# A change to a kernel

A Trainium2 kernel in raw Bass. Each change is traced through the code before it is run; then its result is given, and at the end why.

## The inputs

The reference program's inputs, by name, type and shape:

~~~text
x: float32 [64, 64, 256]
ctx_1024: float32 [64, 256, 256]
L0_xattn_Wq: float32 [256, 1024]
L0_xattn_bq: float32 [1024]
L0_xattn_Wk: float32 [256, 1024]
L0_xattn_bk: float32 [1024]
L0_xattn_Wv: float32 [256, 1024]
L0_xattn_bv: float32 [1024]
L0_xattn_Wo: float32 [1024, 256]
L0_xattn_bo: float32 [256]
L0_xattn_ln_gamma: float32 [256]
L0_xattn_ln_beta: float32 [256]
L0_attn_Wq: float32 [256, 256]
L0_attn_bq: float32 [256]
L0_attn_Wk: float32 [256, 256]
L0_attn_bk: float32 [256]
L0_attn_Wv: float32 [256, 256]
L0_attn_bv: float32 [256]
L0_attn_Wo: float32 [256, 256]
L0_attn_bo: float32 [256]
L0_ffn_Wg: float32 [256, 8]
L0_ffn_Ws1: float32 [256, 512]
L0_ffn_Ws3: float32 [256, 512]
L0_ffn_Ws2: float32 [512, 256]
L0_ffn_We1: float32 [8, 256, 512]
L0_ffn_We3: float32 [8, 256, 512]
L0_ffn_We2: float32 [8, 512, 256]
~~~

## The kernel

This version passes the check below. Parts that the changes do not touch are left out, as marked.

~~~python
from collections import namedtuple
from contextlib import ExitStack
import numpy as np
import concourse.bass as bass
from concourse import mybir
F32 = mybir.dt.float32
F32R = mybir.dt.float32r
I32 = mybir.dt.int32
U32 = mybir.dt.uint32
ALU = mybir.AluOpType
ACT = mybir.ActivationFunctionType
AX_X = mybir.AxisListType.X
P = 128
D = 256
DC = D // P
# ... lines 16 to 19 left out
HEADS = 16
DK = 64
EPS = 1e-5
GB = 4
GROUPS = BATCH // GB
GT = GB * SQ
TILES = GT // P
HALF = HEADS // 2
PAIRS = HALF // 2
# ... lines 29 to 38 stand in the diff
Ahead = namedtuple("Ahead", "load pool act dve pe")
class Region:
    def __init__(self, nc, start, size):
        self.nc, self.at, self.end = nc, start, start + size
    def take(self, name, shape, dt=F32):
        at, size = self.at, -(-4 * int(np.prod(shape[1:])) // 32) * 32
# ... lines 45 to 52 left out
        self.before, n = {}, 0
# ... lines 54 to 66 left out
class Group:
    def __init__(self, at, kind):
        self.at, self.kind = at, kind
        self.cur = kind in (0, 1, GROUPS - 1)
        self.next = kind in (-1, 0, 1)
# ... lines 72 to 79 left out
def ring_order(kind):
    g = Group(None, kind)
    out = []
    if kind == -1:
        out.append(("xT",))
        out += [("q", 1, m) for m in range(2)]
        out.append(("ctxT", 0))
        out += [("fold", 1, h) for h in range(HALF)]
        out += [("ctxT", b) for b in range(1, GB)]
        return out
    for s in range(STEPS):
        half, b = divmod(s, GB)
        if kind == 0 and s == 0:
            out.append(("qbk0",))
        if kind == 0 and s < 2:
            out.append(("wk", s))
        if half == 1 and g.next:
            out.append(("ctxT", b))
        if s == 6 and g.next:
            out.append(("xT",))
        if b == 2 and (g.cur if half else g.prev):
            out += [("v", half, j) for j in range(2)]
        if b == 2 and (g.next if half else g.cur):
            out += [("q", half, m) for m in range(2)]
        if b == 3:
            folds = g.next if half else g.cur
            if g.cur if half else g.prev:
                out.append(("o", half))
            if folds:
                out += [("fold", half, h) for h in range(HALF)]
            if g.cur:
                out += [("pc", s, c) for c in range(DC)]
            if s == 7 and g.next:
                out.append(("qbk",))
        elif (g.cur if s >= 2 else g.prev):
            out += [("pc", s, c) for c in range(DC)]
        if (g.cur if s >= 1 else g.prev):
            out += [("pt", s, k) for k in range(KC)]
    return out
# ... lines 119 to 130 stand in the diff
    if key[:2] in PAIR_BANKS and len(key) == 3:
        return PAIR_BANKS[key[:2]][key[2]]
    return SINGLE_BANKS[key[0]][key[1] if len(key) > 1 else 0]
def cross_attention(nc, ctx, t, x1_dram, ident, early, late, scores_banks, ring, following):
    sb = late.take
    def sem(name):
        return ctx.enter_context(nc.semaphore(name))
    wq_hi = early.take("wq_hi", [P, DC, HEADS * DK], F32R)
    wq_lo = early.take("wq_lo", [P, DC, HEADS * DK], F32R)
    wk_hi = early.take("wk_hi", [P, HALF, D], F32R)
    wk_lo = early.take("wk_lo", [P, HALF, D], F32R)
    wv = sb("wv", [P, DC, HEADS * DK])
    wo = sb("wo", [P, HALF, D])
    bq = sb("bq", [P, HALF])
    bv = sb("bv", [P, HALF])
    wqb = sb("wqb", [P, DC + 1, HEADS])
    wqb_hi = sb("wqb_hi", [P, DC, HEADS], F32R)
    wqb_lo = sb("wqb_lo", [P, DC, HEADS], F32R)
    qbk = sb("qbk", [P, GB, HALF])
# ... lines 150 to 153 left out
    inverse = sb("inverse", [P, PAIRS])
    ctx_raw = early.take("ctx_raw", [P, GB, KC, D])
    ctx_hi = sb("ctx_hi", [P, GB, KC, D], F32R)
    ctx_lo = sb("ctx_lo", [P, GB, KC, D], F32R)
    ctxT_hi = sb("ctxT_hi", [P, GB, DC, SK], F32R)
    ctxT_lo = sb("ctxT_lo", [P, GB, DC, SK], F32R)
# ... lines 160 to 169 left out
    q_hi = early.take("q_hi", [P, PAIRS, GT], F32R)
    q_lo = early.take("q_lo", [P, PAIRS, GT], F32R)
    qk_hi = sb("qk_hi", [P, DC, GB, HALF, SQ], F32R)
    qk_lo = sb("qk_lo", [P, DC, GB, HALF, SQ], F32R)
    probs = sb("probs", [P, 2, PAIRS, SK])
    peak = sb("peak", [P, 2, PAIRS])
    top = sb("top", [P, 2, PAIRS])
    nbias = sb("nbias", [P, 2, PAIRS])
    rsum = sb("rsum", [P, 2, PAIRS])
    rinv = sb("rinv", [P, 2, PAIRS])
    pT_hi = sb("pT_hi", [P, KC, HALF * SQ], F32R)
    pT_lo = sb("pT_lo", [P, KC, HALF * SQ], F32R)
    pc = sb("pc", [P, DC, HALF, GT])
    oT = sb("oT", [P, HALF, GT])
    wstage = pc[:, :, :, :].rearrange("p c h n -> p (c h n)")
    wk_raw = wstage[:, 0:2048].rearrange("p (c n) -> p c n", c=DC)
    wq_raw = wstage[:, 2048:4096].rearrange("p (c n) -> p c n", c=DC)
    biases = oT[:, :, :].rearrange("p h n -> p (h n)").rearrange("p (i n) -> p i n", i=2)
    products = probs[:, :, :, :].rearrange("p s i k -> p s (i k)")
    scores = scores_banks[:, :, :].rearrange("p (s i) n -> p s i n", s=2)
    wq_in = [sem(f"wq_in{i}") for i in range(2)]
    wk_in = [sem(f"wk_in{i}") for i in range(2)]
# ... lines 192 to 198 stand in the diff
    pool_setup = sem("pool_setup")
    setup_hi = sem("setup_hi")
    setup_lo = sem("setup_lo")
    setup_T = sem("setup_T")
    ctx_in = [sem(f"ctx_in{b}") for b in range(GB)]
    x_loaded = sem("x_loaded")
    x_reloaded = sem("x_reloaded")
    filled = [sem(f"filled{k}") for k in range(BANKS_USED)]
    freed = [sem(f"freed{k}") for k in range(BANKS_USED)]
    hi_done = sem("hi_done")
    scores_done = sem("scores_done")
    peak_done = sem("peak_done")
    rinv_done = sem("rinv_done")
    exp_done = sem("exp_done")
    probs_done = sem("probs_done")
    probs_pool = sem("probs_pool")
# ... lines 215 to 217 left out
    ln_done = sem("ln_done")
    resid_done = sem("resid_done")
    tail_stats = sem("tail_stats")
    tail_rstd = sem("tail_rstd")
# ... lines 222 to 232 stand in the diff
    hi_turns = Turns(lambda kind: [key for key in ring_order(kind) if key[0] in SPLIT], -1, GROUPS)
    def bank_at(k):
        return ring[:, k, :] if k < RING else scores_banks[:, k - RING, :]
    def place(g, key, groups_on=0):
# ... lines 237 to 249 left out
        at = (id(eng), semaphores is filled, k)
# ... lines 251 to 258 left out
    def wait_freed(eng, g, key, groups_on=0):
        k, count = place(g, key, groups_on)
        reach(eng, g, freed, k, count)
# ... lines 262 to 271 left out
    def weights_spent(eng, g):
        wait_filled(eng, g, ("fold", 0, HALF - 1), GROUPS - 1 - g.at)
        eng.wait_ge(ctx_split, GB * GROUPS)
    def ring_idle(eng):
        for k in range(BANKS_USED):
# ... lines 277 to 280 left out
    def sync(sp):
        def load_ctx(g, b):
            gn = g.at + 1
            sp.dma_start(ctx_raw[:, b], ctx_tiles[gn * GB + b]
                         if isinstance(gn, int) else
                         ctx_tiles[bass.ds(gn * GB + b, 1)].rearrange("a p k d -> p (a k) d")
# ... lines 287 to 289 left out
        def load_w(name, raw, half, done):
            cols = slice(half * HALF * DK, (half + 1) * HALF * DK)
            sp.dma_start(raw[:, :, cols], t[name][:, cols].rearrange("(c p) n -> p c n", p=P)).then_inc(done[half], 16)
        sp.dma_start(x_in[:, :, :], x_ap(x_tiles, 0)).then_inc(x_loaded, 16)
# ... lines 294 to 300 stand in the diff
        sp.sem_inc(x1_stored, 16)
        for g in turns(sp):
            if g.kind == -1:
                load_ctx(g, 0)
                for b in range(1, GB):
# ... lines 306 to 309 left out
                for tile, name in ((bo, "bo"), (gamma, "ln_gamma"), (beta, "ln_beta")):
                    sp.dma_start(tile[:, :], t[f"L0_xattn_{name}"].partition_broadcast(P)).then_inc(small_in, 16)
                sp.dma_start(wv[:, :, :], t["L0_xattn_Wv"].rearrange("(c p) n -> p c n", p=P)).then_inc(small_in, 16)
                sp.dma_start(wo[:, :, :], t["L0_xattn_Wo"].rearrange("(m p) n -> p m n", p=P)).then_inc(small_in, 16)
                continue
            if g.next:
                sp.wait_ge(ln_done, g.at + 1)
# ... lines 317 to 323 stand in the diff
                sp.dma_start(x_again[:, :, :], x_ap(x_tiles, g.at - 1)).then_inc(x_reloaded, 16)
                if g.kind == GROUPS:
                    for k in range(2, 4):
# ... lines 327 to 336 left out
    def gpsimd(pool):
        nc.gpsimd.memset(ident[:, :], 0.0).then_inc(pool_step, 1)
        nc.gpsimd.memset(power[:, :], -0.5).then_inc(pool_setup, 1)
        nc.gpsimd.memset(inverse[:, :], -1.0).then_inc(pool_setup, 1)
        pool.wait_ge(pool_step, 1)
        nc.gpsimd.affine_select(out=ident[:, :], in_=ident[:, :], compare_op=ALU.not_equal, fill=1.0,
                                base=0, pattern=[[-1, P]], channel_multiplier=1).then_inc(pool_setup, 1)
        pool.wait_ge(pool_setup, 3)
        def split_ctx(g, b, groups_on=0):
            n = g.at + groups_on
# ... lines 347 to 355 stand in the diff
            pool.wait_ge(ready, nth)
            nc.gpsimd.tensor_tensor(rstd[:, which, :], mv[:, which, :, 1], power[:, :],
# ... lines 358 to 393 stand in the diff
                    split_ctx(g, b)
                continue
            if g.kind == GROUPS:
# ... lines 397 to 404 left out
            for s in range(STEPS):
                if s == 4 and g.prev:
                    rsqrt(g, 1, tail_stats, tail_rstd, g.at)
                if s == 4 and g.next:
                    rsqrt(g, 0, ln_stats, ln_rstd, g.at + 2)
                if s in POOL_STEPS:
# ... lines 411 to 413 left out
                if s >= 6 and g.next:
                    split_ctx(g, s - 6)
    def scalar(act):
        def wq_upper(half):
            act.wait_ge(wq_in[half], 16)
            cols = slice(half * HALF * DK, (half + 1) * HALF * DK)
# ... lines 420 to 428 left out
        def ctx_upper(g, b):
            bank, _ = wait_filled(act, g, ("ctxT", b))
            upper(g, None, ctxT_hi[:, b], bank.rearrange("p (c n) -> p c n", c=DC))
        def wk_upper(g, i):
            bank, _ = wait_filled(act, g, ("wk", i))
            pair = PAIRS + 2 * i
            upper(g, None, wk_hi[:, pair:pair + 2, :], bank.rearrange("p (i n) -> p i n", i=2))
        def xT_upper(g):
            bank, _ = wait_filled(act, g, ("xT",))
            upper(g, None, xT_hi[:, :, :], bank.rearrange("p (c n) -> p c n", c=DC))
        def q_upper(g, half, m):
            bank, _ = wait_filled(act, g, ("q", half, m))
            target = 1 - half
            for i in range(2):
                pair = target * PAIRS + 2 * m + i
# ... lines 444 to 446 left out
        def fold_upper(g, half, h):
            bank, _ = wait_filled(act, g, ("fold", half, h))
            upper(g, None, qk_hi[:, :, :, h, :], bank.rearrange("p (c b q) -> p c b q", c=DC, b=GB))
        def pT_upper(g, s, k):
            bank, _ = wait_filled(act, g, ("pt", s, k))
            upper(g, None, pT_hi[:, k, :], bank)
        def exps(g, s):
            act.wait_ge(peak_done, STEPS * g.at + s + 1)
            for p in range(PAIRS):
                nc.scalar.activation(probs[:, s % 2, p, :], scores[:, s % 2, p // 2, (p % 2) * SK:(p % 2 + 1) * SK],
                                     ACT.Exp, bias=nbias[:, s % 2, p:p + 1], scale=SCALE,
                                     accum_out=rsum[:, s % 2, p:p + 1]).then_inc(exp_done, 1)
        def copy_pc(g, s, c):
            at = slice((s + 2) % GB * SQ, ((s + 2) % GB + 1) * SQ)
            bank, free = wait_filled(act, g, ("pc", s, c))
            nc.scalar.activation(pc[:, c, :, at], bank.rearrange("p (h q) -> p h q", h=HALF),
                                 ACT.Identity).then_inc(free, 1)
        for g in turns(act):
            if g.kind == -1:
# ... lines 466 to 472 left out
                for h in range(HALF):
                    fold_upper(g, 1, h)
                for b in range(1, GB):
# ... lines 476 to 478 left out
            for s in range(STEPS):
                half, b = divmod(s, GB)
                if half == 1 and g.next:
                    ctx_upper(g, b)
                if s == 6 and g.next:
                    xT_upper(g)
                if b == 2 and (g.cur if half else g.prev):
                    bank, free = wait_filled(act, g, ("v", half, 0))
                    for i in range(2):
                        pair = (1 - half) * PAIRS + i
# ... lines 489 to 495 stand in the diff
                if g.kind == 0 and s == 2:
                    act.wait_ge(wq_lo_done, 2)
                    act.wait_ge(wqb_done, 1)
                if b == 2 and (g.next if half else g.cur):
                    for m in range(2):
                        q_upper(g, half, m)
                if b == 3:
                    folds = g.next if half else g.cur
                    if folds:
                        for h in range(HALF):
                            fold_upper(g, half, h)
                    if g.cur:
                        for c in range(DC):
                            copy_pc(g, s, c)
                elif (g.cur if s >= 2 else g.prev):
                    for c in range(DC):
                        copy_pc(g, s, c)
# ... lines 513 to 519 stand in the diff
    def vector(dve):
        chain = [None, 0]
        per = {}
        def link(ins):
# ... lines 524 to 526 left out
        def wq_lower(half):
            dve.wait_ge(wq_hi_done, half + 1)
            cols = slice(half * HALF * DK, (half + 1) * HALF * DK)
# ... lines 530 to 535 left out
        def ctx_lower(g, b):
            lower(g, ("ctxT", b), ctxT_lo[:, b], ctxT_hi[:, b], lambda x: x.rearrange("p (c n) -> p c n", c=DC))
        def wk_lower(g, i):
            pairs = slice(PAIRS + 2 * i, PAIRS + 2 * i + 2)
            lower(g, ("wk", i), wk_lo[:, pairs, :], wk_hi[:, pairs, :], lambda x: x.rearrange("p (i n) -> p i n", i=2))
        def xT_lower(g):
            lower(g, ("xT",), xT_lo[:, :, :], xT_hi[:, :, :], lambda x: x.rearrange("p (c n) -> p c n", c=DC))
        def q_lower(g, half, m):
# ... lines 544 to 546 left out
            for i in range(2):
                pair = target * PAIRS + 2 * m + i
                last = nc.vector.scalar_tensor_tensor(
                    out=q_lo[:, 2 * m + i, :], in0=ring[:, k, i * GT:(i + 1) * GT], scalar=bq[:, pair:pair + 1],
                    in1=q_hi[:, 2 * m + i, :], op0=ALU.add, op1=ALU.subtract)
            last.then_inc(freed[k], 1)
        def fold_lower(g, half, h):
            lower(g, ("fold", half, h), qk_lo[:, :, :, h, :], qk_hi[:, :, :, h, :],
                  lambda x: x.rearrange("p (c b q) -> p c b q", c=DC, b=GB))
        def pT_lower(g, s, k):
            lower(g, ("pt", s, k), pT_lo[:, k, :], pT_hi[:, k, :], lambda x: x)
        def peaks(g, s):
            dve.wait_ge(scores_done, STEPS * g.at + s + 1)
            link(nc.vector.tensor_reduce(peak[:, s % 2, :],
                                         scores[:, s % 2, :, :].rearrange("p j (i k) -> p (j i) k", i=2), AX_X, ALU.max))
            constant = qbk[:, s % GB, s // GB * PAIRS:(s // GB + 1) * PAIRS]
            link(nc.vector.scalar_tensor_tensor(out=top[:, s % 2, :], in0=peak[:, s % 2, :], scalar=SCALE,
                                                in1=constant, op0=ALU.mult, op1=ALU.add))
# ... lines 565 to 572 stand in the diff
                                         AX_X, ALU.add))
        def keep_qbk(g, key=("qbk",)):
            bank, free = wait_filled(dve, g, key)
            for i in range(2):
                rows = slice(i * SQ, (i + 1) * SQ)
                for hp in range(2):
                    last = nc.vector.scalar_tensor_tensor(
                        out=qbk[hp * SQ:(hp + 1) * SQ, i:GB:2, :],
                        in0=bank[rows, 0:TILES * HEADS].rearrange("p (n m e) -> p n m e", n=TILES, e=2)[:, :, :, hp],
                        scalar=SCALE,
                        in1=wqb[rows, DC, :].rearrange("p (m e) -> p m e", e=2)[:, :, hp].unsqueeze(1)
                        .broadcast_to([SQ, TILES, HALF]),
                        op0=ALU.mult, op1=ALU.add)
            last.then_inc(free, 1)
        def normalise(g, s):
            dve.wait_ge(exp_done, PAIRS * (STEPS * g.at + s + 1))
            link(nc.vector.reciprocal(rinv[:, s % 2, :], rsum[:, s % 2, :]))
            nc.vector.tensor_tensor(probs[:, s % 2], probs[:, s % 2],
                                    rinv[:, s % 2, :].unsqueeze(2).broadcast_to([P, PAIRS, SK]),
                                    ALU.mult).then_inc(probs_done, 1)
        def add_o(g, half, out):
            bank, free = wait_filled(dve, g, ("o", half))
            nc.vector.tensor_tensor(out[:, :, :], bank.rearrange("p (n d) -> p n d", n=TILES), resid[:, :, :],
                                    ALU.add).then_inc(free, 1)
        def ln_stats_of(src, which, ready):
            for n in range(TILES):
                last = nc.vector.bn_stats(stats[:, which, n, :], src[:, n, :])
                if n + 1 < TILES:
# ... lines 601 to 607 stand in the diff
                    last.then_inc(dve_step, 1)
                    chain[1] += 1
            link(last)
            nc.vector.tensor_scalar(mv[:, which, :, 1], mv[:, which, :, 1], EPS, None,
                                    ALU.add).then_inc(ready, 1)
        def ln_apply(src, out, which):
            for n in range(TILES):
                last = nc.vector.tensor_scalar(out[:, n, :], src[:, n, :], mv[:, which, n, 0:1],
                                               rstd[:, which, n:n + 1], ALU.subtract, ALU.mult)
# ... lines 617 to 620 left out
        def both(fn, linked=False):
# ... lines 622 to 629 left out
        def add_beta(g):
            dve.wait_ge(x_reloaded, 16 * g.at)
            both(lambda n: nc.vector.tensor_tensor(x_again[:, n, :], x_again[:, n, :], beta[:, :], ALU.add),
                 linked=True)
        for g in turns(dve):
            if g.kind == -1:
# ... lines 636 to 655 left out
                for h in range(HALF):
                    fold_lower(g, 1, h)
                for b in range(1, GB):
# ... lines 659 to 664 left out
            elif g.kind == 1:
                start = total + chain[1]
                per["loop"] = per_loop = LINKS_PER_GROUP
                chain[:] = [start + (g.at - 1) * per_loop, 0]
            elif g.kind == GROUPS - 1:
                assert chain[1] == per["loop"], chain[1]
                chain[:] = [start + (GROUPS - 2) * per["loop"], 0]
            for s in range(STEPS):
                half, b = divmod(s, GB)
                if s == 0 and g.kind == 0:
                    dve.wait_ge(wqb_done, 1)
                    keep_qbk(g, ("qbk0",))
                    wait_freed(dve, g, ("qbk0",))
                    dve.wait_ge(small_in, 16 * 6)
                elif s == 0 and g.cur:
                    wait_freed(dve, g, ("qbk",), -1)
                if g.cur:
# ... lines 682 to 684 left out
                if half == 1 and g.next:
                    ctx_lower(g, b)
                if s == 6 and g.next:
                    xT_lower(g)
                if b == 2 and (g.cur if half else g.prev):
                    bank, free = wait_filled(dve, g, ("v", half, 1))
                    for i in range(2):
                        pair = (1 - half) * PAIRS + 2 + i
                        last = nc.vector.tensor_scalar(oT[:, pair, :], bank[:, i * GT:(i + 1) * GT],
                                                       bv[:, pair:pair + 1], None, ALU.add)
# ... lines 695 to 699 left out
                if b == 3:
                    folds = g.next if half else g.cur
                    if s == 7 and g.cur:
# ... lines 703 to 707 left out
                    if folds:
                        for h in range(HALF):
                            fold_lower(g, half, h)
                    if s == 7 and g.next:
                        keep_qbk(g)
                if b == 2 and (g.next if half else g.cur):
                    for m in range(2):
                        q_lower(g, half, m)
                if s == 6 and g.prev:
                    both(lambda n: nc.vector.scalar_tensor_tensor(
                        out=z[:, n, :], in0=z[:, n, :], scalar=mv[:, 1, n, 0:1], in1=gamma[:, :],
                        op0=ALU.subtract, op1=ALU.mult), linked=True)
                    both(lambda n: nc.vector.scalar_tensor_tensor(
                        out=z[:, n, :], in0=z[:, n, :], scalar=rstd[:, 1, n:n + 1], in1=x_again[:, n, :],
                        op0=ALU.mult, op1=ALU.add)).then_inc(tail_done, 1)
# ... lines 723 to 725 left out
                if s == 4 and g.next:
# ... lines 727 to 732 left out
                if s == 5 and g.next:
                    dve.wait_ge(ln_rstd, g.at + 2)
                    dve.wait_ge(resid_done, g.at + 1)
                    wait_filled(dve, g, ("xT",), -1)
                    ln_apply(x_in, xln, 0).then_inc(ln_done, 1)
                if (g.cur if s >= 1 else g.prev):
# ... lines 739 to 742 left out
                if g.cur and s not in POOL_STEPS:
                    normalise(g, s)
                if s == 4 and g.cur:
# ... lines 746 to 748 left out
                    both(lambda n: nc.vector.tensor_tensor(resid[:, n, :], xln[:, n, :], bo[:, :], ALU.add)
                         ).then_inc(resid_done, 1)
    def tensor(pe):
# ... lines 752 to 765 left out
        def do_scores(g, s):
            half, b = divmod(s, GB)
            if half == 0:
                wait_freed(pe, g, ("ctxT", b), -1)
# ... lines 770 to 777 stand in the diff
                        if half == 0:
                            wait_freed(pe, g, ("fold", 1, h), -1)
                        else:
                            wait_freed(pe, g, ("fold", 0, h))
# ... lines 782 to 785 left out
        def do_ctxT(g, b):
            pe.wait_ge(ctx_in[b], 16 * (g.at + 2))
            bank, done = bank_for(pe, g, ("ctxT", b))
# ... lines 789 to 791 left out
                    last = nc.tensor.transpose(bank[:, at:at + P], ctx_raw[:, b, k, c * P:(c + 1) * P], ident[:, :])
            last.then_inc(done, 1)
        def do_fold(g, half, pairs):
            target = 1 - half
# ... lines 796 to 803 stand in the diff
                        for e, (bank, done) in enumerate(to):
                            rows = slice(e * DK, (e + 1) * DK)
                            ins = nc.tensor.matmul(bank[:, c * GT:(c + 1) * GT],
                                                   w[rows, target * PAIRS + p, c * P:(c + 1) * P], v[rows, p, :],
# ... lines 808 to 810 left out
        def do_pc(g, s, parts=range(DC)):
            b = (s + 2) % GB
            if s == 0:
                for k in range(KC):
                    wait_freed(pe, g, ("pt", STEPS - 1, k), -1)
            else:
                for k in range(KC):
                    wait_freed(pe, g, ("pt", s - 1, k))
            if s >= 2:
                pe.wait_ge(ctx_split, GB * g.at + b + 1)
            for c in parts:
                bank, done = bank_for(pe, g, ("pc", s, c))
                at = slice(c * P, (c + 1) * P)
# ... lines 824 to 833 stand in the diff
                    last = nc.tensor.transpose(bank[:, p * P:(p + 1) * P],
                                               probs[:, (s - 1) % 2, p, k * P:(k + 1) * P], ident[:, :])
                last.then_inc(done, 1)
        def do_v(g, half):
            for c in range(DC):
                wait_freed(pe, g, ("pc", half * GB + 1, c))
            for j in range(2):
                bank, done = bank_for(pe, g, ("v", half, j))
                for i in range(2):
                    for c in range(DC):
                        for hp in range(2):
                            h = 4 * j + 2 * i + hp
                            col = ((1 - half) * HALF + h) * DK
                            last = nc.tensor.matmul(bank[hp * DK:(hp + 1) * DK, i * GT:(i + 1) * GT],
                                                    wv[:, c, col:col + DK], pc[:, c, h, :],
                                                    start=(c == 0), stop=(c == DC - 1))
                last.then_inc(done, 1)
        def do_o(g, half):
# ... lines 852 to 854 left out
            first = (1 - half) * PAIRS
            for n in range(TILES):
                for m in range(first, first + PAIRS):
                    last = nc.tensor.matmul(bank[:, n * D:(n + 1) * D], oT[:, m, n * P:(n + 1) * P], wo[:, m, :],
                                            start=(m == first), stop=(m == first + PAIRS - 1))
            last.then_inc(done, 1)
        def do_xT(g):
            pe.wait_ge(ln_done, g.at + 2)
            bank, done = bank_for(pe, g, ("xT",))
# ... lines 864 to 868 left out
        def do_wkT(g, i):
            pe.wait_ge(wk_in[1], 16)
            bank, done = bank_for(pe, g, ("wk", i))
            wk_pairs(bank, PAIRS + 2 * i).then_inc(done, 1)
        def do_qbk(g, key=("qbk",)):
            bank, done = bank_for(pe, g, key)
            for n in range(TILES):
                at = slice(n * P, (n + 1) * P)
                last = exact3(bank[:, n * HEADS:(n + 1) * HEADS],
                              [((xT_hi[:, c, at], xT_lo[:, c, at]), (wqb_hi[:, c, :], wqb_lo[:, c, :]))
                               for c in range(DC)])
            last.then_inc(done, 1)
        def do_q(g, half, parts=range(2)):
            target = 1 - half
            if half == 1:
                wait_freed(pe, g, ("xT",))
            for m in parts:
                bank, done = bank_for(pe, g, ("q", half, m))
                for i in range(2):
                    col = (target * PAIRS + 2 * m + i) * P
# ... lines 889 to 892 left out
        for g in turns(pe):
            if g.kind == -1:
# ... lines 895 to 904 left out
                do_fold(g, 1, range(PAIRS // 2))
                pe.wait_ge(setup_lo, 2)
                do_fold(g, 1, range(PAIRS // 2, PAIRS))
                for b in range(1, GB):
                    do_ctxT(g, b)
                continue
            for s in range(STEPS):
                half, b = divmod(s, GB)
                if g.cur:
                    do_scores(g, s)
                if g.kind == 0 and s == 0:
                    pe.wait_ge(wqb_done, 1)
                    do_qbk(g, ("qbk0",))
# ... lines 918 to 921 left out
                if g.kind == 0 and s == 3:
                    for i in range(2):
                        wait_freed(pe, g, ("wk", i))
                if half == 1 and g.next:
                    do_ctxT(g, b)
                if s == 6 and g.next:
                    do_xT(g)
                if b == 2 and (g.cur if half else g.prev):
                    do_v(g, half)
                if b == 2 and (g.next if half else g.cur):
                    do_q(g, half)
                if b == 3:
                    folds = g.next if half else g.cur
                    if g.cur if half else g.prev:
                        do_o(g, half)
                    if folds:
                        do_fold(g, half, range(PAIRS))
                    if g.cur:
                        do_pc(g, s)
                    if s == 7 and g.next:
                        do_qbk(g)
                elif (g.cur if s >= 2 else g.prev):
                    do_pc(g, s)
                if (g.cur if s >= 1 else g.prev):
                    do_pT(g, s)
                if g.kind == GROUPS:
                    if s == 0:
                        pe.wait_ge(exp_done, PAIRS * STEPS * GROUPS)
# ... lines 950 to 953 left out
TOKENS = BATCH * SQ
NT = TOKENS // P
# ... lines 956 to 972 left out
        self.at, self.kind = at, kind
# ... lines 974 to 984 left out
def pair_order(kind):
    g = Pair(None, kind)
    out = []
    for s in range(2):
        if g.has(s, 2):
            out.append(("xT", s))
# ... lines 991 to 1007 left out
BANKS = (("xT", "qk", "o"), ("y", "pT0"), ("qkT", "x3T", "gate"), ("pT1", "v"))
def bank_of(key):
    name = f"pT{key[2]}" if key[0] == "pT" else key[0]
    return next(k for k, names in enumerate(BANKS) if name in names)
def self_attention(nc, ctx, t, x1_dram, x2_dram, xl_dram, xT_dram, logits, ident, early, ring, scores, load_ahead, ahead):
    def sb(name, shape, dt=F32, room=early):
        return room.take("s_" + name, shape, dt)
    def sem(name):
        return ctx.enter_context(nc.semaphore("s_" + name))
# ... lines 1017 to 1029 left out
    biases = sb("biases", [P, 3 * D])
# ... lines 1031 to 1057 left out
    pool_past = sem("pool_past")
# ... lines 1059 to 1073 left out
    scores_done = sem("scores_done")
    shifted_done = sem("shifted_done")
    exp_done = sem("exp_done")
    rinv_done = sem("rinv_done")
    probs_done = sem("probs_done")
# ... lines 1079 to 1081 left out
    dve_step = sem("dve_step")
    pool_step = sem("pool_step")
    dve_past = sem("dve_past")
# ... lines 1085 to 1097 left out
        at = (id(eng), semaphores is filled, k)
# ... lines 1099 to 1106 left out
    def wait_freed(eng, g, key, pairs_on=0):
        k, count = place(g, key, pairs_on)
        reach(eng, g, freed, k, count)
# ... lines 1110 to 1124 left out
    def load(sp):
# ... lines 1126 to 1128 left out
        for i, name in enumerate(("bq", "bk", "bo")):
            sp.dma_start(biases[:, i * D:(i + 1) * D], t[f"L0_attn_{name}"].partition_broadcast(P)
# ... lines 1131 to 1134 left out
        for s in range(2):
            sp.sem_inc(xl_stored[s], 16)
            sp.sem_inc(x2_stored[s], 16)
            sp.sem_inc(x3T_stored[s], 16)
# ... lines 1139 to 1183 left out
    def inverse_spread(pool, g, s):
        first, second = g.has(s, 3), g.has(s, -2)
        if first or second:
# ... lines 1187 to 1190 left out
            pool.sem_inc(pool_past, 1)
# ... lines 1192 to 1194 left out
    def pool_step_at(pool, g, s):
        inverse_spread(pool, g, s)
        if g.has(s, 3):
            if g.has(s, 2):
                wait_filled(pool, g, ("xT", s))
            o = (s + 1) % 2
            pool.sem_inc(pool_past, 1)
            normalised(xn[:, :], x1[:, o, :], 0).then_inc(ln_done, 1)
        if g.has(s, 2):
            wait_freed(pool, g, ("qk", s))
            nc.gpsimd.tensor_tensor(turned, turned, spun[:, 1, :], ALU.add).then_inc(turn_done, 1)
        if g.has(s, -2):
# ... lines 1207 to 1210 left out
            pool.sem_inc(pool_past, 1)
            normalised(xl[:, s, :], x2[:, s, :], 1).then_inc(l3_done, 1)
        if g.has(s, 0):
            pool.wait_ge(rinv_done, g.tile(s, 1))
            heads = probs[:, s, :].rearrange("p (h k) -> p h k", k=SQ)
            nc.gpsimd.tensor_tensor(heads, heads, rinv[:, :].unsqueeze(2).broadcast_to([P, SH, SQ]),
                                    ALU.mult).then_inc(probs_done, 1)
# ... lines 1218 to 1223 left out
    def act_start(act):
# ... lines 1225 to 1232 left out
        nc.scalar.activation(bias[:, :], biases[:, :], ACT.Identity).then_inc(bias_hi, 1)
# ... lines 1234 to 1236 left out
    def act_step(act, g, s):
        o = (s + 1) % 2
        if g.has(s, 2):
            bank, _ = wait_filled(act, g, ("xT", s))
# ... lines 1241 to 1256 left out
        if g.has(s, 0):
            act.wait_ge(shifted_done, g.tile(s, 1))
            nc.scalar.activation(probs[:, s, :], probs[:, s, :], ACT.Exp, scale=HEAD_SCALE).then_inc(exp_done, 1)
# ... lines 1260 to 1296 left out
    def dve_start(dve):
# ... lines 1298 to 1305 left out
        nc.vector.scalar_tensor_tensor(out=bias[:, :], in0=bias_lo[:, :], scalar=table[:, 2 * HD + 1:2 * HD + 2],
                                       in1=bias_even[:, :], op0=ALU.mult, op1=ALU.add).then_inc(bias_done, 1)
# ... lines 1308 to 1311 left out
    def mean_of(dve, which, stats_at):
        dve.wait_ge(dve_step, stats_at)
        dve.sem_inc(dve_past, 1)
        step(nc.vector.bn_aggr(mv[:, which, :], stats[:, which, :]))
        return chain[0] + chain[1]
    def dve_step_at(dve, g, s):
# ... lines 1318 to 1335 left out
        if g.has(s, -2):
# ... lines 1337 to 1340 left out
            nc.vector.tensor_tensor(x2[:, s, :], bank[:, 0:D], x1_again[:, s, :], ALU.add).then_inc(free, 1)
# ... lines 1342 to 1355 left out
        if g.has(s, 3) or g.has(s, -2):
            dve.wait_ge(dve_step, means)
            which = slice(0 if g.has(s, 3) else 1, 2 if g.has(s, -2) else 1)
            nc.vector.tensor_scalar(mv[:, which, 1], mv[:, which, 1], EPS, None, ALU.add).then_inc(ln_stats, 1)
# ... lines 1360 to 1365 left out
        if g.has(s, 0):
            dve.wait_ge(exp_done, g.tile(s, 1))
            if g.has(s, -1):
                dve.wait_ge(probs_done, g.tile(s))
# ... lines 1370 to 1407 left out
    def pe_step(pe, g, s):
# ... lines 1409 to 1433 left out
        if g.has(s, 2):
            wait_freed(pe, g, ("xT", s))
# ... lines 1436 to 1459 left out
        if g.has(s, -1):
            pe.wait_ge(probs_done, g.tile(s))
# ... lines 1462 to 1506 left out
TOP = 2
# ... lines 1508 to 1530 left out
    def __init__(self, at, first=False, last=False):
        self.at, self.first, self.last = at, first, last
# ... lines 1533 to 1545 left out
PARTS = 4
# ... lines 1547 to 1551 left out
def shared_expert(nc, ctx, ident, early, low, temps, wide, shared, shared_in, experts, experts_in, x2_dram, xT_dram, table, out, logits, rows_zero, expert_of, banks):
# ... lines 1553 to 1556 left out
    def sem(name):
        return ctx.enter_context(nc.semaphore("f_" + name))
    first_temp = temps.at
    before = sb("before", [P, P])
# ... lines 1561 to 1569 left out
    both = sb("both", [P, NT, E])
# ... lines 1571 to 1586 left out
    parts = sb("parts", [P, TOP, NT, PARTS])
# ... lines 1588 to 1615 left out
    py = banks[0]
# ... lines 1617 to 1629 left out
    pool_step = sem("pool_step")
# ... lines 1631 to 1652 left out
    exp_done = sem("exp_done")
# ... lines 1654 to 1684 left out
    def ahead_pool(pool):
        nc.gpsimd.memset(before[:, :], 1.0).then_inc(pool_step, 1)
        nc.gpsimd.memset(ones[:, :], 1.0).then_inc(pool_setup, 1)
        nc.gpsimd.memset(carry[:, :, :], 1.0).then_inc(pool_step, 1)
        pool.wait_ge(pool_step, 2)
# ... lines 1690 to 1703 left out
    def gpsimd(pool):
# ... lines 1705 to 1711 left out
        for i in range(BATCHES):
            k, of = chunks_of(i)
            pool.wait_ge(spread, 2 * i + 2)
            nc.gpsimd.tensor_tensor(by_tile[:, i % 2],
                                    in_tile[:, i % 2].unsqueeze(2).broadcast_to([P, CHUNKS, PARTS, RT]),
                                    parts[:, k, of, :].unsqueeze(3).broadcast_to([P, CHUNKS, PARTS, RT]),
                                    ALU.mult).then_inc(parted, 1)
# ... lines 1719 to 1733 left out
    def scalar(act):
# ... lines 1735 to 1738 left out
        nc.scalar.activation(gates[:, :, :], logits[:, :, :], ACT.Exp, scale=-1.0).then_inc(exp_done, 1)
# ... lines 1740 to 1766 left out
    def add_y(dve, q):
        dve.wait_ge(x2_in[q % 2], 16 * (q // 2 + 1))
        for n in range(QT):
            dve.wait_ge(down_done, QT * (FC * q + FC - 1) + n + 1)
            nc.vector.scalar_tensor_tensor(out=x2[:, q % 2, n, :], in0=py[:, n, 0:D], scalar=OUT_SCALE,
                                           in1=x2[:, q % 2, n, :], op0=ALU.mult, op1=ALU.add).then_inc(y_out, 1)
    def vector(dve):
# ... lines 1774 to 1780 left out
        def routing():
            dve.wait_ge(exp_done, 1)
# ... lines 1783 to 1803 left out
            tt(both[:, :, :], hot[:, 0], hot[:, 1], ALU.add).then_inc(chosen, 1)
# ... lines 1805 to 1858 left out
        def table_out():
# ... lines 1860 to 1866 left out
            tt(table[:, :, 1], found[:, 2, :], none[:, :], ALU.add).then_inc(table_ready, 1)
        pieces = routing()
        for i in range(STRIPS):
# ... lines 1870 to 1872 left out
            tt(h[:, i % 2, :], up[:, (2 * i + 1) % 3, :], h[:, i % 2, :],
               ALU.mult).then_inc(h_done, 1)
# ... lines 1875 to 1897 left out
        at = slice(f * P, (f + 1) * P)
# ... lines 1899 to 1961 left out
def routed_experts(nc, ctx, ident, rest, index, spare, xl_dram, table, out, experts, w2, expert_of, banks, shares):
# ... lines 1963 to 1965 left out
    def sem(name):
        return ctx.enter_context(nc.semaphore("r_" + name))
# ... lines 1968 to 1983 left out
    py = banks[0][:, 2:4, :]
# ... lines 1985 to 2000 left out
    pool_past = sem("pool_past")
# ... lines 2002 to 2012 left out
    def gpsimd(pool):
# ... lines 2014 to 2017 left out
        def gather(s, n):
            nc.gpsimd.tensor_copy(index[:, s:s + 1], tokens[:, at(n), 0]).then_inc(index_done, 1)
            pool.wait_ge(index_done, n + 2 - GATHERED)
            pool.sem_inc(pool_past, 1)
# ... lines 2022 to 2024 left out
        pool.sem_inc(pool_past, 1)
# ... lines 2026 to 2029 left out
        for g in several(pool):
            for s in range(g.tiles):
# ... lines 2032 to 2041 left out
                pool.sem_inc(pool_past, 1)
                nc.gpsimd.indirect_dma_start(
                    out=out[:, :], out_offset=bass.IndirectOffsetOnAxis(ap=index[:, s:s + 1], axis=0),
                    in_=y[:, s % YB, :], in_offset=None, compute_op=ALU.add).then_inc(added, 16)
# ... lines 2046 to 2079 left out
    def vector(dve):
# ... lines 2081 to 2092 left out
        def weigh(g, s, n):
# ... lines 2094 to 2097 left out
            nc.vector.tensor_scalar(y[:, o, :], py[:, o % 2, 0:D], table[:, at(n - 1), 1], None,
                                    ALU.mult).then_inc(y_out, 1)
# ... lines 2100 to 2106 left out
        for g in several(dve):
            for s in range(g.tiles):
# ... lines 2109 to 2115 left out
                nc.vector.tensor_tensor(h[:, s % 2, :], p3_[s % 2], h[:, s % 2, :], ALU.mult).then_inc(h_done, 1)
# ... lines 2117 to 2181 left out
def transformer_block(nc, t, out):
# ... lines 2183 to 2185 left out
    xT = nc.dram_tensor("x2_normalised_T", (D, TOKENS), F32, kind="Internal").ap()
# ... lines 2187 to 2279 left out
~~~

## The check

Each version is built for the chip and then run in the instruction-level simulator with its race detector on. The run must end, and the outputs must be finite and agree with the reference within bounds. A version can fail by a data race, a semaphore race, a deadlock, NaN or inf, wrong values, a read of memory that it has not written, or a refusal by the build. The simulator fills memory that was never written with NaN and refuses most reads of bytes that still belong to an earlier tile.

## Change 1, to the kernel above

~~~diff
--- before.py
+++ after.py
@@ -29,10 +29,12 @@
 STEPS = 2 * GB
 SCALE = 1.0 / float(np.sqrt(DK))
 RING = 4
-BANKS_USED = RING + 2
-LINKS_PER_GROUP = 33
-POOL_STEPS = range(1, 7)
+BANKS_USED = RING + 4
+LINKS_PER_GROUP = 32
+POOL_STEPS = range(1, 8)
+EXPS_FIRST = (2, 3, 6, 7)
 WQB_STEPS = 7
+WQB_COUNT = WQB_STEPS * DC * 2
 WARM = 18
 Opening = namedtuple("Opening", "load start step")
 Stage = namedtuple("Stage", "sync gpsimd scalar vector tensor")
@@ -119,12 +121,12 @@
 PAIR_BANKS = {
     ("pc", 0): (0, 1), ("pt", 0): (2, 3), ("pc", 1): (0, 1), ("pt", 1): (2, 3),
     ("v", 0): (0, 1), ("q", 0): (2, 3), ("pc", 2): (0, 1), ("pt", 2): (2, 0),
-    ("pc", 3): (1, 2), ("pt", 3): (0, 3), ("pc", 4): (2, 0), ("pt", 4): (3, 1),
+    ("pc", 3): (1, 2), ("pt", 3): (6, 7), ("pc", 4): (2, 0), ("pt", 4): (3, 1),
     ("pc", 5): (0, 3), ("pt", 5): (1, 0), ("v", 1): (1, 0), ("q", 1): (1, 2),
-    ("pc", 6): (3, 0), ("pt", 6): (1, 3), ("pc", 7): (1, 3), ("pt", 7): (0, 2),
-    ("fold", 0): (4, 5, 1, 2, 0, 3, 4, 5), ("fold", 1): (4, 5, 1, 3, 2, 0, 4, 5),
+    ("pc", 6): (3, 0), ("pt", 6): (1, 3), ("pc", 7): (1, 2), ("pt", 7): (7, 3),
+    ("fold", 0): (1, 2, 4, 5, 6, 7, 0, 3), ("fold", 1): (1, 2, 4, 5, 6, 7, 3, 0),
 }
-SINGLE_BANKS = {"ctxT": (1, 2, 2, 2), "o": (3, 0), "wk": (0, 1), "xT": (3,), "qbk": (2,), "qbk0": (3,)}
+SINGLE_BANKS = {"ctxT": (1, 2, 2, 2), "o": (3, 0), "wk": (0, 1), "xT": (3,), "qbk": (6,), "qbk0": (3,)}
 def ring_bank(key, kind):
     if kind == -1:
         return ring_order(kind).index(key) % RING
@@ -192,7 +194,6 @@
     small_in = sem("small_in")
     bq_in = sem("bq_in")
     bk_in = sem("bk_in")
-    bq_wide_in = sem("bq_wide_in")
     wqb_done = sem("wqb_done")
     wq_hi_done = sem("wq_hi_done")
     wq_lo_done = sem("wq_lo_done")
@@ -222,11 +223,8 @@
     tail_done = sem("tail_done")
     x1_stored = sem("x1_stored")
     dve_step = sem("dve_step")
-    wqb_step = sem("wqb_step")
     pool_step = sem("pool_step")
-    sp_past = sem("sp_past")
-    dve_past = sem("dve_past")
-    pool_past = sem("pool_past")
+    past = sem("past")
     bank_turns = [Turns(lambda kind, k=k: [key for key in ring_order(kind) if ring_bank(key, kind) == k], -1, GROUPS)
                   for k in range(BANKS_USED)]
     SPLIT = ("ctxT", "xT", "fold", "pt", "wk", "q")
@@ -294,7 +292,7 @@
         load_w("L0_xattn_Wq", wq_raw, 0, wq_in)
         load_w("L0_xattn_Wk", wk_raw, 0, wk_in)
         sp.dma_start(biases[:, 0], t["L0_xattn_bk"].partition_broadcast(P)).then_inc(bk_in, 16)
-        sp.dma_start(biases[:, 1], t["L0_xattn_bq"].partition_broadcast(P)).then_inc(bq_wide_in, 16)
+        sp.dma_start(biases[:, 1], t["L0_xattn_bq"].partition_broadcast(P)).then_inc(bk_in, 16)
         sp.dma_start(bq[:, :], t["L0_xattn_bq"].rearrange("(m p) -> p m", p=P),
                      allow_slow_non_contiguous=True).then_inc(bq_in, 16)
         load_w("L0_xattn_Wq", wq_raw, 1, wq_in)
@@ -317,7 +315,7 @@
                 sp.dma_start(x_in[:, :, :], x_ap(x_tiles, g.at + 1)).then_inc(x_loaded, 16)
                 for b in range(GB):
                     sp.wait_ge(ctx_split, GB * g.at + b + 1)
-                    sp.sem_inc(sp_past, 1)
+                    sp.sem_inc(past, 1)
                     wait_filled(sp, g, ("ctxT", b), -1)
                     load_ctx(g, b)
             if g.prev:
@@ -347,9 +345,9 @@
             pool.wait_ge(ctx_in[b], 16 * (n + 2))
             if g.cur:
                 wait_filled(pool, g, ("pc", (GB + b + 2) % STEPS, DC - 1))
-            pool.sem_inc(pool_past, 1)
+            pool.sem_inc(past, 1)
             nc.gpsimd.tensor_copy(ctx_hi[:, b], ctx_raw[:, b]).then_inc(pool_step, 1)
-            pool.wait_ge(pool_step, 1 + GB * (n + 1) + b + 1)
+            pool.wait_ge(pool_step, WQB_COUNT + 2 + GB * (n + 1) + b + 1)
             nc.gpsimd.tensor_tensor(ctx_lo[:, b], ctx_raw[:, b], ctx_hi[:, b],
                                     ALU.subtract).then_inc(ctx_split, 1)
         def rsqrt(g, which, ready, done, nth):
@@ -358,36 +356,36 @@
                                     ALU.pow).then_inc(done, 1)
         def normalise(g, s):
             pool.wait_ge(exp_done, PAIRS * (STEPS * g.at + s + 1))
-            pool.sem_inc(pool_past, 1)
+            pool.sem_inc(past, 1)
             nc.gpsimd.tensor_tensor(rinv[:, s % 2, :], rsum[:, s % 2, :], inverse[:, :], ALU.pow).then_inc(rinv_done, 1)
             pool.wait_ge(rinv_done, len(POOL_STEPS) * g.at + s)
-            pool.sem_inc(pool_past, 1)
+            pool.sem_inc(past, 1)
             nc.gpsimd.tensor_tensor(probs[:, s % 2], probs[:, s % 2],
                                     rinv[:, s % 2, :].unsqueeze(2).broadcast_to([P, PAIRS, SK]),
                                     ALU.mult).then_inc(probs_pool, 1)
         def weights_by_bk(half, c):
-            done = WQB_STEPS * (DC * half + c)
+            done = 1 + WQB_STEPS * (DC * half + c)
             cols = slice(half * HALF * DK, (half + 1) * HALF * DK)
             nc.gpsimd.tensor_tensor(products[:, 0, cols], wq_raw[:, c, cols], biases[:, 0, cols],
-                                    ALU.mult).then_inc(wqb_step, 1)
-            pool.wait_ge(wqb_step, done + 1)
+                                    ALU.mult).then_inc(pool_step, 1)
+            pool.wait_ge(pool_step, done + 1)
             n = DK // 2
             parts = products[:, 0, cols].rearrange("p (h d) -> p h d", d=DK)
             for i in range(WQB_STEPS - 1):
                 out = parts[:, :, 0:n] if n > 1 else wqb[:, c, half * HALF:(half + 1) * HALF].unsqueeze(2)
-                nc.gpsimd.tensor_tensor(out, parts[:, :, 0:n], parts[:, :, n:2 * n], ALU.add).then_inc(wqb_step, 1)
-                pool.wait_ge(wqb_step, done + i + 2)
+                nc.gpsimd.tensor_tensor(out, parts[:, :, 0:n], parts[:, :, n:2 * n], ALU.add).then_inc(pool_step, 1)
+                pool.wait_ge(pool_step, done + i + 2)
                 n //= 2
         for g in turns(pool):
             if g.kind == -1:
                 rsqrt(g, 0, ln_stats, ln_rstd, 1)
-                pool.wait_ge(bk_in, 16)
+                pool.wait_ge(bk_in, 32)
                 for half in range(2):
                     pool.wait_ge(wq_in[half], 16)
                     for c in range(DC):
                         weights_by_bk(half, c)
-                nc.gpsimd.tensor_copy(wqb_hi[:, :, :], wqb[:, 0:DC, :]).then_inc(wqb_step, 1)
-                pool.wait_ge(wqb_step, WQB_STEPS * DC * 2 + 1)
+                nc.gpsimd.tensor_copy(wqb_hi[:, :, :], wqb[:, 0:DC, :]).then_inc(pool_step, 1)
+                pool.wait_ge(pool_step, WQB_COUNT + 2)
                 nc.gpsimd.tensor_tensor(wqb_lo[:, :, :], wqb[:, 0:DC, :], wqb_hi[:, :, :],
                                         ALU.subtract).then_inc(wqb_done, 1)
                 for b in range(GB):
@@ -489,7 +487,7 @@
                         last = nc.scalar.activation(oT[:, pair, :], bank[:, i * GT:(i + 1) * GT], ACT.Identity,
                                                     bias=bv[:, pair:pair + 1])
                     last.then_inc(free, 1)
-                if g.cur and s in (2, 3, 6):
+                if g.cur and s in EXPS_FIRST:
                     exps(g, s)
                 if g.kind == 0 and s < 2:
                     wk_upper(g, s)
@@ -513,7 +511,7 @@
                 if (g.cur if s >= 1 else g.prev):
                     for k in range(KC):
                         pT_upper(g, s, k)
-                if g.cur and s not in (2, 3, 6):
+                if g.cur and s not in EXPS_FIRST:
                     exps(g, s)
                 if g.kind == GROUPS:
                     between("act", act, s)
@@ -565,8 +563,7 @@
             nc.vector.tensor_tensor(nbias[:, s % 2, :], constant, top[:, s % 2, :],
                                     ALU.subtract).then_inc(peak_done, 1)
         def biases_product():
-            dve.wait_ge(bk_in, 16)
-            dve.wait_ge(bq_wide_in, 16)
+            dve.wait_ge(bk_in, 32)
             link(nc.vector.scalar_tensor_tensor(out=products[:, 1], in0=biases[:, 1], scalar=SCALE, in1=biases[:, 0],
                                                 op0=ALU.mult, op1=ALU.mult))
             link(nc.vector.tensor_reduce(wqb[:, DC, :], products[:, 1].rearrange("p (h d) -> p h d", d=DK),
@@ -601,7 +598,7 @@
                     last.then_inc(dve_step, 1)
                     chain[1] += 1
             link(last)
-            dve.sem_inc(dve_past, 1)
+            dve.sem_inc(past, 1)
             for n in range(TILES):
                 last = nc.vector.bn_aggr(mv[:, which, n, :], stats[:, which, n, :])
                 if n + 1 < TILES:
@@ -770,8 +767,10 @@
             if not (g.kind == 0 and s < 2):
                 pe.wait_ge(exp_done, PAIRS * (STEPS * g.at + s - 1))
             if b == 0 and not (g.kind == 0 and s == 0):
-                for h in (HALF - 2, HALF - 1):
+                for h in (2, 3):
                     wait_freed(pe, g, ("fold", 1 - half, h), half - 1)
+            if s == 1 and g.kind != 0:
+                wait_freed(pe, g, ("qbk",), -1)
             for p in range(PAIRS):
                 if b == 0:
                     for h in (2 * p, 2 * p + 1):
@@ -796,8 +795,8 @@
             for p in pairs:
                 if p % 2 == 0:
                     wait_freed(pe, g, ("q", half, p // 2))
-                if g.kind != -1 and p % 2 == 0:
-                    pe.wait_ge(exp_done, PAIRS * (STEPS * g.at + half * GB + GB - 1))
+                if g.kind != -1 and p in (1, 2):
+                    pe.wait_ge(exp_done, PAIRS * (STEPS * g.at + half * GB + GB - 2 + p))
                 to = [bank_for(pe, g, ("fold", half, 2 * p + e)) for e in range(2)]
                 for c in range(DC):
                     for n, (w, v) in enumerate(((wk_hi, q_hi), (wk_hi, q_lo), (wk_lo, q_hi))):
@@ -824,10 +823,12 @@
                 exact3(bank, [((ctx_hi[:, b, k, at], ctx_lo[:, b, k, at]), (pT_hi[:, k, :], pT_lo[:, k, :]))
                               for k in range(KC)]).then_inc(done, 1)
         def do_pT(g, s):
-            if s - 1 in POOL_STEPS:
+            if s == 0:
+                pe.wait_ge(probs_pool, len(POOL_STEPS) * g.at)
+            elif s - 1 in POOL_STEPS:
                 pe.wait_ge(probs_pool, len(POOL_STEPS) * g.at + s - 1)
             else:
-                pe.wait_ge(probs_done, 2 * g.at + s)
+                pe.wait_ge(probs_done, g.at + 1)
             for k in range(KC):
                 bank, done = bank_for(pe, g, ("pt", s, k))
                 for p in range(PAIRS):
~~~

### Trace

1. The diff, hunk by hunk.
- Constants: `BANKS_USED` 6 to 8, so ring keys reach all four `scores_banks`. `LINKS_PER_GROUP` 33 to 32. `POOL_STEPS` 1..7. `EXPS_FIRST = (2, 3, 6, 7)`. `WQB_COUNT`.
- `PAIR_BANKS`, `SINGLE_BANKS`: `pt 3` to (6, 7), `pc 7` to (1, 2), `pt 7` to (7, 3), both folds spread over eight banks, `qbk` to bank 6.
- Semaphores: `bq_wide_in` folds into `bk_in`, `wqb_step` into `pool_step`, three `*_past` into `past`.
- Sync: the bq load increments `bk_in`; `past`.
- Pool: `split_ctx` threshold, `normalise` markers, `weights_by_bk` counts, `wqb_hi`.
- ACT: `exps` for step 7 moves ahead.
- DVE: `biases_product` waits for 32; `past`.
- PE: `do_scores` fold waits and a `qbk` wait; `do_fold` exp waits; `do_pT` probs waits.

2. `pool_step`. The `ident` memset gives 1. One `weights_by_bk` call does a product plus `WQB_STEPS - 1` = 6 adds, so 7. With DC = 2 and two halves there are four calls: 28 = `WQB_COUNT`. First call: `done = 1`, wait 2 after the product, last add waits 1+5+2 = 8. Last call: `done = 22`, ending at 29. `wqb_hi` makes 30, and `pool.wait_ge(pool_step, WQB_COUNT + 2)` waits for 30. The first `split_ctx` (n = -1, b = 0) makes 31 and waits 30+0+0+1 = 31. One engine increments and each wait follows; exact.

3. `bk_in`. Two DMAs add 16 each, and both printed waits now ask for 32, the full total, so it does not matter which lands first. The Trainium skill's DMA page warns that a shared semaphore can reach a partial count through another transfer's engines; waiting for the total of all transfers avoids that. `past` has several incrementers, but no printed line waits on it, so no wait there can be met by the wrong increment.

4. Does the DVE link count agree? `normalise` has one `link`. DVE formerly normalised steps 0 and 7, and now only step 0. That is 33 - 1 = 32.

5. Probs waits. Pool does steps 1..7, 7 per group. `do_pT(g, 0)` reads step 7 of the group before: 7*at. `do_pT(g, 1)` reads step 0, done by DVE once per group: at+1. `do_pT(g, 7)` reads step 6: 7*at+6. `normalise` waits for `rinv_done` 7*at+s, its s-th increment of the group. All match.

6. Does the early `exps(g, 7)` overwrite probs still in use? It writes `probs[:, 1]`, last read by `do_pT(g, 6)` for step 5. ACT ran `pT_upper(g, 6, k)` in its step 6, after those banks were filled, so the read is over. The early position is needed: a fold now waits for that exp.

7. Which scores occupy which banks? `scores_banks[:, :, :].rearrange("p (s i) n -> p s i n", s=2)` puts even steps in ring numbers 4, 5 and odd steps in 6, 7. Ring users of 4..7 must follow the exps of the scores there.

8. Folds at s = 3, half = 0. p = 0 uses banks 1, 2. At p = 1 the wait is `GB - 2 + p` = 3 steps, so exps 0..2 are done, and banks 4, 5 hold step 2. At p = 2 the wait is 4 steps, exp 3 done, banks 6, 7. At p = 3 banks 0, 3. At s = 7, half = 1, the counts are 7 and 8. Every fold is guarded.

9. `pt 3` in (6, 7) comes after the fold of half 0, which runs whenever `g.cur`; that fold already waited for exp 3 on PE's own stream. `do_scores(g, 5)` rewrites 6, 7: at s = 4 `do_pc` waited for `("pt", 3, k)` freed. Closed.

10. `do_scores` return to 4..7. At s = 4 or next s = 0, h = 2, 3 are waited for: those are banks 4, 5 in both tables. At s = 1 banks 6, 7: folds 4, 5 were waited for in step 0's pair loop, `qbk` (bank 6) by the new wait, `pt 7` (bank 7) by `do_pc(g, 0)` through `("pt", STEPS - 1, k), -1`. The `kind != 0` condition fits, because group -1 has no `qbk` and its keys use banks modulo `RING`.

11. `qbk` in bank 6 at s = 7 is written under `g.next`, after the fold of half 1, which also runs only under `g.next`. That fold waited for exp 7. Closed.

12. Does `pt 7`, k = 0, bank 7, have the same cover? Its condition is `g.cur if s >= 1`, while the fold of half 1 runs under `folds = g.next if half else g.cur`. For kind GROUPS-1, `self.cur` is true and `self.next = kind in (-1, 0, 1)` is false. So in the last current group PE at s = 7 runs `do_scores(g, 7)` (writes 6, 7), `do_o(g, 1)`, no fold, `do_pc(g, 7)`, no `qbk`, then `do_pT(g, 7)`, which transposes into bank 7.

13. What could order that write after `exps(g, 7)`, which reads `scores[:, 1, 1, ...]`, the same bank 7?
- `do_scores(g, 7)` waits for exps through step 6 only, PAIRS*(8*at+6) being steps 0..5 plus the pair counts of its formula.
- `do_pc(g, 7)` waits for `pt 6` freed, which DVE gives in step 6. It takes bank 1, last held by `pt 6`, and bank 2, last held by `pc 4` here, since `ctxT` and `q 1` are absent.
- `do_pT` waits for `probs_pool` 7*at+6, which is step 6; Pool's `normalise(g, 6)` needs exp 6.
- The ring's last holder of bank 7 is `pt 3`, k = 1, freed at step 3.
None involves exp 7 or peaks 7.

14. Correction to step 13: the `do_scores(g, 7)` threshold is PAIRS*(8*at+6), so exps 0..5. This is weaker still, and the conclusion is unchanged.

15. Left-out lines: the start of `do_o` and `bank_for` are not printed. `do_o` takes bank 0, last held by `pc 6`, c = 1, which ACT frees in its step 6, and the `oT` values from `v` are also step 6 work, before `exps(g, 7)` in ACT's order. In the kernel as it stood, folds needed their own `pe.wait_ge(exp_done, ...)` for score banks, which suggests `bank_for` adds no such wait. PE never has to wait for ACT's `copy_pc(g, 7)` before `do_pT`.

16. Consequence: PE may write bank 7 while ACT, or DVE in `peaks(g, 7)`, still reads step 7's scores. The Trainium skill's PSUM page says a TensorE write and another engine's access to one bank and quadrant at once is a collision, with no arbitration. The PE queue order places the pT write after the scores write, but not after the readers.

17. Weighing: the semaphore merges, counts and fold guards close. The one fault is `pt 7` into bank 7 in group GROUPS-1, where the fold that carried the exp wait is absent. No printed line orders the two accesses, and a wrong-value outcome would come only behind the race. The forecast is a data race on PSUM, subject only to the unprinted body of `bank_for`.

Verdict before the run: it fails with a data race (chance of passing: 9 in 100).

### Result

The version failed with a data race.

~~~text
PsumBankConflict: PSUM bank conflict (core 0): PE WRITE(banks0) and the earlier DVE READ(banks0) both use PSUM bank 3, partitions 0-31, and nothing orders them: the earlier instruction is DVE instruction #1603 and engine PE is only synchronized with DVE instructions through #1602.
Prior Instruction I-4278 : DVE TensorReduce wait:S[scores_done]>=128 out=[dt.float32@peak_194_set+4:[[8, 128], [1, 4]]] in=[dt.float32@banks0_set+1024:[[2048, 128], [256, 4], [1, 256]]] op=AluOpType.max axis=AxisListType.X  update:S[dve_step]++1
Current Instruction I-8111 :  PE Matmult wait:S[probs_pool]>=111 out=[dt.float32@banks0_set+1536:[[2048, 128], [1, 128]]] in=[dt.float32@ident_49_set:[[128, 128], [1, 128]], dt.float32@probs_193_set:[[2048, 128], [1, 128]]] start_tensor_calc=True stop_tensor_calc=True is_transpose=True tile_size=(128, 128) tile_position=(0, 0) 
~~~

## Trying a fix

Step 12 found it. DVE's `scores_done>=128` is 8*15+8, `peaks(g, 7)` of the last group; PE's `probs_pool>=111` is 7*15+6, `do_pT(g, 7)`. Message bank 3, `banks0` offset 1536, is ring bank 7. The skipped fold's exp wait must be supplied there.

~~~diff
--- before.py
+++ after.py
@@ -830,4 +830,6 @@
             else:
                 pe.wait_ge(probs_done, g.at + 1)
+            if s == STEPS - 1 and not g.next:
+                pe.wait_ge(exp_done, PAIRS * (STEPS * g.at + STEPS))
             for k in range(KC):
                 bank, done = bank_for(pe, g, ("pt", s, k))
~~~

The wait counts every exp through step 7; each follows `peak_done`, so both readers of bank 7 finish before the transpose. ACT issues `exps(g, 7)` before `copy_pc` and `pT_upper` of step 7, and its scores precede the wait on PE, so no cycle appears. Earlier groups already wait this way in the fold. No increment or link count moves. A further fault in the draining group or in the hand-over of banks could still have been hidden. Chance of passing: 88 in 100.

The patched version passed the check.

The run confirms that the wait for the exps through step 7 closes the fault, and the check found no second one; the patched version was not run on a chip. It cures the fault, and gives up only the last group's overlap of `exps(g, 7)` with the transposes. "must be supplied there" is too strong: the wait could also stand before the last group's `do_pc(g, s)`, or `("pt", 7)` could name a bank without scores.

## Why change 1 failed

The deciding rule is the Trainium skill's PSUM page: two engines on one bank and quadrant must be ordered. Before the change `pt 7` stood in ring banks (0, 2), away from the scores, so no exp wait was needed in a group without a half 1 fold. A chip would collide on overlap, and an early write would destroy scores still to be read.

The trace in hindsight. The forecast was right. Step 12 decided it, by finding that the last current group has no half 1 fold; step 13 found no other wait.

One claim is false: step 13's "waits for exps through step 6 only". The threshold PAIRS·(8·at + 6) covers steps 0..5, as step 14 corrects; the conclusion stands.

Step 15 rested partly on the unprinted body of `bank_for`; the message settles that doubt, since nothing orders the pair. Step 16 named both ACT and DVE as readers; the message names the DVE reduce, and the patched version's wait covers both.

To carry over. When a bank table moves a key into a bank that another engine reads, find the wait that covers those readers and check that its block runs in every group where the key is written, the last group included.
